# A change to a kernel

A Trainium2 kernel in raw Bass. Each change is traced through the code before it is run; then its result is given, and at the end why.

## The inputs

From the reference program:

~~~python
kernel_name = 'mk_gnn_resnorm_d4_gnn_r32_2a4489'
~~~

The reference program's inputs, by name, type and shape:

~~~text
x: float32 [3125, 64]
src: int32 [103125]
dst: int32 [103125]
edge_attr_64: float32 [103125, 64]
edge_type_8: int32 [103125]
edge_weight1: float32 [103125, 1]
L0_gnn_weight: float32 [8, 64, 64]
L0_gnn_h_bias: float32 [64]
L0_gnn_loop_weight: float32 [64, 64]
L1_gnn_W: float32 [64, 64]
L1_gnn_b: float32 [64]
L1_gnn_gamma: float32 [64]
L1_gnn_beta: float32 [64]
L3_gnn_W1: float32 [64, 64]
L3_gnn_b1: float32 [64]
L3_gnn_W2: float32 [64, 64]
L3_gnn_b2: float32 [64]
L3_gnn_linear_coef: float32 [64, 1]
~~~

## The kernel

This version passes the check below. Parts that the changes do not touch are left out, as marked.

~~~python
import concourse.bass as bass
from concourse import mybir
N = 3125
F = 64
E = 103125
R = 8
P = 128
NT = -(-N // P)
TAIL = N - (NT - 1) * P
J = 15
BE = P * J
NB = -(-E // BE)
assert NB % 2 == 0
LAST = E - BE
REPEATED = ((NB - 1) * BE - LAST) // J
# ... lines 16 to 19 left out
PAIRS = [(0, 1, 2), (3, 4, 5), (6, 7)]
TRIO = 3
TRIOS = J // TRIO
# ... lines 23 to 28 stand in the diff
ALU = mybir.AluOpType
ACT = mybir.ActivationFunctionType
AX = mybir.AxisListType.X
GNN0, GNN1, GNN2, GNN3 = range(4)
def build(nc, A, out):
    def sb(name, shape, dt=F32):
        return nc.alloc_sbuf_tensor(name, list(shape), dt)
    def sem(name):
        return nc.alloc_semaphore(name)
    table = [nc.dram_tensor("table_typed", (N * R, F), F32, kind="Internal").ap(),
# ... lines 39 to 45 stand in the diff
    iota_row = sb("iota_row", [P, P])
    iota_tile = sb("iota_tile", [P, NT])
    row_no = sb("row_no", [P, 1])
    ident = sb("ident", [P, P])
    ones = sb("ones", [P, P])
    zero_mat = sb("zero_mat", [P, P])
    src_i = sb("src_i", [P, NB * J], I32)
    dst_i = sb("dst_i", [P, NB * J], I32)
    type_i = sb("type_i", [P, NB * J], I32)
    typed_i = sb("typed_i", [P, NB * J], I32)
# ... lines 56 to 64 left out
    earlier = sb("earlier", [P, NB * J])
    inside = earlier
    scat_i = sb("scat_i", [P, NB * J], I32)
    first_f = sb("first_f", [1, NB])
    first = sb("first", [P, NB])
    win_i = sb("win_i", [P, NB], I32)
    win_t = sb("win_t", [P, NB], I32)
    win_lo = sb("win_lo", [P, NB])
# ... lines 73 to 79 stand in the diff
    xc = sb("xc", [P, NT, F])
    tmp = sb("tmp", [P, NT, F])
    agg = sb("agg", [P, NT, W1])
    seed = sb("seed", [P, NT, W1])
    stat = sb("stat", [P, NT])
# ... lines 85 to 92 stand in the diff
    g_bias = sb("g_bias", [P, F])
    gamma = sb("gamma", [P, F])
    beta = sb("beta", [P, F])
# ... lines 96 to 98 left out
    mlp_b2 = sb("mlp_b2", [P, F])
    coef = sb("coef", [P, F])
    idx = sb("idx", [P, 2, J], I32)
# ... lines 102 to 104 left out
    far_idx = sb("far_idx", [P, 2, J], I32)
    attn = sb("attn", [P, 2, J])
    weighted = sb("weighted", [P, J, W1])
    ends_row = [sb(f"ends_row{s}", [4, BE], BF16) for s in range(2)]
    take_src = sb("take_src", [4, P], BF16)
# ... lines 110 to 124 stand in the diff
    spread = [sb(f"spread{s}", [P, SLOT_ROWS, W1]) for s in range(2)]
    spread_hot = sb("spread_hot", [P, 2, P])
# ... lines 127 to 133 stand in the diff
    far_x = [halves[0][:, s * J * F:(s + 1) * J * F].rearrange("p (j f) -> p j f", f=F) for s in range(2)]
    parts = [a[:, 0:3 * J * W1 // 2 + 1].bitcast(BF16)[:, 0:3 * J * W1].rearrange("p (k j f) -> p k j f", k=3, f=W1)
             for a in (halves[1], seed[:, :, :].rearrange("p t f -> p (t f)"))]
# ... lines 137 to 141 left out
    sums = [nc.alloc_psum_tensor(f"sums{g}", [P, 512], F32) for g in range(4)]
    bank_t = nc.alloc_psum_tensor("bank_t", [P, 512], F32)
    bank_h = nc.alloc_psum_tensor("bank_h", [P, 512], F32)
    wide = [nc.alloc_psum_tensor(f"wide{g}", [P, 512], F32) for g in range(2)]
    part = [bank_t[:, 384:384 + W1], bank_h[:, 384:384 + W1]]
    degs = wide[0][:, 0:NT]
    src_in, dst_in, x_in, wts_in, w_in = sem("src_in"), sem("dst_in"), sem("x_in"), sem("wts_in"), sem("w_in")
# ... lines 149 to 168 stand in the diff
    out_done = sem("out_done")
    src_hot_ready = sem("src_hot_ready")
# ... lines 171 to 173 left out
    ends_loaded = sem("ends_loaded")
    ends_cast = sem("ends_cast")
    ends_out = sem("ends_out")
    cleared = sem("cleared")
    landed = [sem("landed0"), sem("landed1")]
    scatter_ready = sem("scatter_ready")
    pool_seen = sem("pool_seen")
# ... lines 181 to 183 left out
    parts_out = sem("parts_out")
    final_in = sem("final_in")
    class Sems:
        def __init__(self, way):
            self.rows_in = [sem(f"{way}_rows_in{s}") for s in range(2)]
            self.idx_staged = sem(f"{way}_idx_staged")
# ... lines 190 to 192 left out
    class SumSems(Sems):
        def __init__(self, way):
            super().__init__(way)
            self.main_done = sem(f"{way}_main_done")
# ... lines 197 to 200 left out
    class AttendSems(Sems):
        def __init__(self, way):
            super().__init__(way)
            self.windowed = True
            self.win_in = [sem(f"{way}_win_in{s}") for s in range(2)]
# ... lines 206 to 223 left out
    near, far, attend = SumSems("near"), SumSems("far"), AttendSems("attend")
# ... lines 225 to 228 left out
    def casts_of(S):
        return TRIOS if S is near or not S.windowed else 2 * TRIOS
    finals = [t[:, :, :] for t in spread]
    for big in (*whole, *halves):
# ... lines 233 to 238 stand in the diff
                body(i, False)
            body(NB // 2 - 1, True)
        else:
            with eng.Fori(0, NB // 2) as i:
                body(i, False)
# ... lines 244 to 255 left out
    with nc.Block() as block:
        @block.sync
        def _(sp):
            flat_w = A["edge_weight1"].rearrange("e o -> (e o)")
            for t, a, s in ((src_i, A["src"], src_in), (type_i, A["edge_type_8"], src_in),
                            (dst_i, A["dst"], dst_in)):
                sp.dma_start(t[:, 0:(NB - 1) * J].rearrange("p (b j) -> p b j", j=J), edges(a)).then_inc(s, 16)
                sp.dma_start(t[:, (NB - 1) * J:], a[LAST:E].rearrange("(p j) -> p j", j=J)).then_inc(s, 16)
# ... lines 264 to 284 stand in the diff
                    sp.dma_start(ends_row[s][:, :], ends[:, bass.ds(2 * i + s, 1), :].rearrange("r b e -> r (b e)"))\
# ... lines 286 to 305 stand in the diff
                def body(i, last):
                    load(i, 0, i * (2 * BE))
# ... lines 308 to 320 stand in the diff
            sp.wait_ge(out_done, 32)
        @block.gpsimd
        def _(pool):
            pool.iota(iota_row[:, :], pattern=[[1, P]], base=0, channel_multiplier=0,
                      allow_small_or_imprecise_dtypes=True).then_inc(consts, 1)
            pool.iota(iota_tile[:, :], pattern=[[1, NT]], base=0, channel_multiplier=0,
                      allow_small_or_imprecise_dtypes=True).then_inc(consts, 1)
# ... lines 328 to 378 stand in the diff
                if layer == GNN0:
                    pool.wait_ge(flag_ready, 1)
                pool.wait_ge(near.main_done, SLOTS + (layer + 1) * NB)
                far_way(pool, lambda: gathers(layer, far, layer * NB))
# ... lines 383 to 398 stand in the diff
                            in_offset=bass.IndirectOffsetOnAxis(ap=far_idx[:, s, j:j + 1], axis=0)).then_inc(S.rows_in[s], 16)
# ... lines 400 to 408 stand in the diff
                            pool.sem_inc(pool_seen, 1)
                            if q == 0 and not last:
                                fetch(s, v + 2)
                            pool.wait_ge(landed[n % 2], i * (16 * TRIO * TRIOS) + 16 * TRIO * (n // 2 + 1))
                            pool.sem_inc(pool_seen, 1)
                            if q == 1:
                                pool.sem_inc(S.blocks_in, 1)
                            for k in range(TRIO):
                                j = q * TRIO + k
                                pool.indirect_dma_start(
                                    out=scattered[n % 2][k][:, :],
                                    out_offset=bass.IndirectOffsetOnAxis(ap=idx[:, s, j:j + 1], axis=0),
                                    in_=rows[s][:, j, :], in_offset=None, compute_op=ALU.add).then_inc(landed[n % 2], 16)
                pool.sem_inc(S.blocks_in, 1)
                fetch(0, 0)
                fetch(1, 1)
# ... lines 425 to 431 stand in the diff
            act.dma_start(x[:, 0:NT - 1, :], A["x"][0:(NT - 1) * P, :].rearrange("(t p) f -> p t f", p=P))\
# ... lines 433 to 443 stand in the diff
            for h in range(2):
                q = slice(h * F, (h + 1) * F)
                act.dma_start(mlp1[q, q], A["L3_gnn_W1"]).then_inc(wts_in, 16)
                act.dma_start(mlp2[q, q], A["L3_gnn_W2"]).then_inc(wts_in, 16)
                act.dma_start(mlp_b1[q, :], A["L3_gnn_b1"].rearrange("(f o) -> f o", o=1)).then_inc(wts_in, 16)
            def copy_transposed(base):
# ... lines 450 to 471 stand in the diff
                def transposed(v, u):
                    n = len(PAIRS[u]) * P
                    act.wait_ge(S.t_ready, 3 * v + u + 1)
                    act.activation(eaT[u][:, 0:n], bank_t[:, 0:n], ACT.Copy).then_inc(S.t_copied, 1)
# ... lines 476 to 481 left out
                def weighted_part(v, s, k):
                    act.wait_ge(S.part_ready, 2 * v + k + 1)
                    act.activation(parts[s][:, k, :, :], weighted[:, :, :], ACT.Copy).then_inc(S.part_cast, 1)
                def body(i, last):
                    for s in range(2):
                        v = 2 * i + s
                        ahead = not (last and s == 1)
                        if ahead:
                            transposed(v + 1, 0)
                            hidden(v + 1, 0)
                        act.wait_ge(S.logit_ready, v + 1)
                        act.activation(attn[:, s, :], logit[:, s, :], ACT.Exp).then_inc(S.attn_ready, 1)
                        if ahead:
                            transposed(v + 1, 1)
                        weighted_part(v, s, 0)
                        if ahead:
                            hidden(v + 1, 1)
                            transposed(v + 1, 2)
                        weighted_part(v, s, 1)
# ... lines 501 to 506 stand in the diff
                                           sums[2 + (s + q) % 2][:, 0:TRIO * W1].rearrange("p (j f) -> p j f", f=W1),
                                           ACT.Copy).then_inc(S.seen_copied, 1)
                for u in range(len(PAIRS)):
# ... lines 510 to 520 stand in the diff
        @block.tensor
        def _(pe):
            pe.sem_inc(near.main_done, SLOTS)
            pe.sem_inc(near.merged, SLOTS)
            pe.sem_inc(far.merged, FAR_SLOTS)
            pe.sem_inc(src_hot_used, SLOTS)
            pe.sem_inc(attend.unit_done, SLOTS * len(PAIRS))
            pe.sem_inc(near.broadcast, SLOTS * TRIOS)
            def transpose_nodes(base):
                for g in range(-(-NT // 4)):
                    if g >= 2:
                        pe.wait_ge(tr_copied, base + g - 1)
                    for k in range(min(4, NT - 4 * g)):
                        last = pe.transpose((bank_t, bank_h)[g % 2][0:F, k * P:(k + 1) * P], x[:, 4 * g + k, :], ident[:, :])
                    last.then_inc(tr_done, 1)
            def start_sums(lhsT):
                for g, (t0, t1) in enumerate(BANK_TILES):
                    for t in range(t0, t1):
                        lhs, rhs = lhsT(t)
                        pe.matmul(sums[g][:, (t - t0) * W1:(t - t0 + 1) * W1], lhs, rhs,
                                  start=(t == t0), stop=True, skip_group_check=True)
            def merge(slot, done):
                for g, (t0, t1) in enumerate(BANK_TILES):
                    last = pe.matmul(sums[g][:, 0:(t1 - t0) * W1], spread_hot[:, slot, :],
                                     spread[slot][:, t0:t1, :].rearrange("p t f -> p (t f)"),
                                     start=False, stop=True, skip_group_check=True)
                last.then_inc(done, 1)
            def unit_transpose(S, v, k, s, u):
# ... lines 549 to 551 left out
                for c, q in enumerate(PAIRS[u]):
                    at = min(2 * q, J - 2) * F
                    last = pe.transpose(bank_t[:, c * P:(c + 1) * P], ea[s][:, at:at + P], ident[:, :])
                last.then_inc(S.t_ready, 1)
# ... lines 556 to 562 left out
            def unit_out(S, v, u):
# ... lines 564 to 566 left out
                for c, q in enumerate(PAIRS[u]):
                    at = min(2 * q, J - 2) * F
                    last = pe.matmul(wide[at // 512][:, at % 512:at % 512 + P], hidT[u][:, c * P:(c + 1) * P],
# ... lines 570 to 581 left out
                def body(i, last):
                    for s in range(2):
                        v = 2 * i + s
                        if layer == GNN1:
                            pe.wait_ge(src_hot_ready, v + 1)
                            for j in range(J):
                                mm = pe.matmul(degs, src_hot[s][:, j, :], src_tile[s][:, j, :],
                                               start=False, stop=True, skip_group_check=True)
                            mm.then_inc(src_hot_used, 1)
                        pe.wait_ge(S.hot_ready, v0 + v + 1)
                        pe.wait_ge(S.rows_in[s], (i + v0 // 2) * (16 * J) + 16 * J)
                        for j in range(J):
                            mm = pe.matmul(part[s], hot[s][:, j, :], rows[s][:, j, :], start=(j == 0), stop=(j == J - 1))
                        mm.then_inc(S.main_done, 1)
                        if layer == GNN0:
                            for n in (0, 1):
                                broadcast(S, v, i, s, n, take_src, wide)
                        pe.wait_ge(S.spread_ready, v0 + v + 1)
                        merge(s, S.merged)
                        if layer == GNN0:
                            for n in range(2, TRIOS):
                                broadcast(S, v, i, s, n, take_src, wide)
                blocks(pe, body, False)
            def far_blocks(v0):
                def body(i, last):
                    for s in range(2):
                        for j in range(J):
                            pe.wait_ge(far.spread_ready, (v0 + 2 * i + s) * J + j + 1)
                            merge((s + j) % 2, far.merged)
                blocks(pe, body, False)
            def attend_blocks(S):
# ... lines 613 to 630 left out
                def sum_same(v, s, after):
                    pe.wait_ge(S.weighted, v + 1)
                    pe.wait_ge(S.compared, after + SLOTS)
                    for q in range(TRIOS):
                        pe.wait_ge(S.seen_copied, v * TRIOS + q + 1)
                        for k in range(TRIO):
                            j = q * TRIO + k
                            for p in range(3):
                                mm = pe.matmul(sums[2 + (s + q) % 2][:, k * W1:(k + 1) * W1], src_same[s][:, j, :],
                                               parts[s][:, p, j, :], start=(p == 0), stop=(p == 2))
                        mm.then_inc(S.seen, 1)
                def body(i, last):
                    for s in range(2):
# ... lines 644 to 650 left out
                        def src(*trios):
                            for q in trios:
                                cast(v, i, s, of_dst + q)
                        def dst(*trios):
# ... lines 655 to 681 left out
                pe.sem_inc(S.broadcast, SLOTS * casts_of(S))
# ... lines 683 to 686 left out
                for n in range(of_dst):
                    cast(0, 0, 0, n)
# ... lines 689 to 710 stand in the diff
            for g in range(-(-NT // 4)):
# ... lines 712 to 718 stand in the diff
            pe.matmul(degs, zero_mat[:, :], iota_tile[:, :], start=True, stop=True, skip_group_check=True)
            start_sums(lambda t: (ident[:, :], seed[:, t, :]))
            near_blocks(GNN1, NB)
# ... lines 722 to 729 left out
        def _(dve):
            steps = [0]
            def step(ins):
                steps[0] += 1
                ins.then_inc(dve_step, 1)
                dve.wait_ge(dve_step, steps[0])
# ... lines 736 to 740 left out
            def inverse_root(a):
                roots[0] += 1
                step(dve.reciprocal(a[:, :], a[:, :]))
                dve.sem_inc(root_in, 1)
# ... lines 745 to 754 left out
            def read_sums(layer, all_near):
                dve.wait_ge(near.merged, SLOTS + all_near)
                far_way(dve, lambda: far_blocks(layer, layer * NB))
                for g, (t0, t1) in enumerate(BANK_TILES):
                    last = dve.tensor_copy(agg[:, t0:t1, :], sums[g][:, 0:(t1 - t0) * W1].rearrange("p (t f) -> p t f", f=W1))
# ... lines 760 to 836 left out
            def near_blocks(layer, v0):
# ... lines 838 to 844 left out
                def body(i, last):
                    for s in range(2):
# ... lines 847 to 859 left out
                        dve.tensor_tensor(spread[s][:, 0:NT, :], part[s].unsqueeze(1).to_broadcast([P, NT, W1]),
                                          win_mask[:, bass.ds(v, 1), :].rearrange("p b t -> p (b t)").unsqueeze(2)
                                          .to_broadcast([P, NT, W1]), ALU.mult).then_inc(S.spread_ready, 1)
                        if layer == GNN0:
                            for n in range(TRIOS):
                                dve.wait_ge(S.broadcast, TRIOS * (v + SLOTS) + n + 1)
                                for k in range(TRIO):
                                    c = v * J + n * TRIO + k
                                    mm = dve.scalar_tensor_tensor(
                                        same[s][:, n * TRIO + k, :], bank_of(wide, s, n, S)[:, k * P:(k + 1) * P], src_f[:, bass.ds(c, 1)],
                                        before[:, :], ALU.is_equal, ALU.mult, accum_out=earlier[:, bass.ds(c, 1)])
                                mm.then_inc(S.compared, 1)
                one_hots(0, 0)
                blocks(dve, body, True)
            def far_blocks(layer, v0):
                S = far
                def body(i, last):
                    for s in range(2):
                        v = 2 * i + s
                        dve.wait_ge(S.rows_in[s], (i + v0 // 2) * (16 * J) + 16 * J)
                        for j in range(J):
                            q = (s + j) % 2
                            g = (v0 + v) * J + j
                            dve.wait_ge(S.merged, g + FAR_SLOTS - 1)
                            dve.tensor_scalar(far_mask[:, q, :], iota_tile[:, :], far_hi[:, bass.ds(v * J + j, 1)],
                                              None, ALU.is_equal).then_inc(S.mask_done, 1)
                            one_hot(spread_hot[:, q, :], iota_row[:, :], far_lo[:, bass.ds(v * J + j, 1)],
                                    edge_scale(layer, s, j, v * J + j))
                            dve.wait_ge(S.mask_done, g + 1)
                            dve.tensor_tensor(spread[q][:, 0:NT, :],
                                              rows[s][:, j, :].unsqueeze(1).to_broadcast([P, NT, W1]),
                                              far_mask[:, q, :].unsqueeze(2).to_broadcast([P, NT, W1]), ALU.mult)\
                               .then_inc(S.spread_ready, 1)
                blocks(dve, body, False)
                dve.wait_ge(S.merged, FAR_SLOTS + (v0 + NB) * J)
            dve.sem_inc(attend.msg_done, 1)
            dve.sem_inc(attend.mlp_copied, 1)
            dve.sem_inc(attend.t_copied, 1)
            dve.sem_inc(attend.seen_copied, SLOTS)
            for S in (near, attend):
                dve.sem_inc(S.compared, SLOTS)
            dve.sem_inc(prod_used, 2)
# ... lines 902 to 906 left out
            dve.memset(spread[0][:, :, :], 0.0).then_inc(cleared, 1)
            for s in range(2):
                dve.memset(rows[s][:, :, F:W1], 1.0)
                dve.memset(msg[s][:, :, F:W1], 1.0)
# ... lines 911 to 940 stand in the diff
                                   dst_i[:, :].rearrange("p (b j) -> p b j", j=J), per_block, ALU.subtract))
# ... lines 942 to 948 stand in the diff
                                   win_hi[:, :].unsqueeze(2).to_broadcast([P, NB, NT]), ALU.is_equal))
            step(dve.tensor_scalar(inside[:, :], rel[:, :], 0.0, None, ALU.is_ge))
            step(dve.tensor_scalar(outside[:, :], rel[:, :], float(WINDOW), None, ALU.is_lt))
            step(dve.tensor_tensor(inside[:, :], inside[:, :], outside[:, :], ALU.mult))
            step(dve.tensor_scalar(outside[:, :], inside[:, :], -1.0, 1.0, ALU.mult, ALU.add))
# ... lines 954 to 959 stand in the diff
            step(dve.memset(rel[0:REPEATED, (NB - 1) * J:], -1.0))
            step(dve.tensor_single_scalar(tmp_i[:, :], dst_i[:, :], P - 1, ALU.bitwise_and))
# ... lines 962 to 969 left out
            step(dve.tensor_single_scalar(tmp_i[:, :], src_i[:, :], 7, ALU.arith_shift_right))
            step(dve.tensor_copy(src_hi[:, :], tmp_i[:, :]))
            step(dve.tensor_copy(src_f[:, :], src_i[:, :]))
# ... lines 973 to 982 stand in the diff
            layer_norm(tmp[:, :, :], x[:, :, :])
            dve.sem_inc(x_ready, 1)
            step(dve.tensor_scalar(stat[:, :], agg[:, :, F], 1.0, None, ALU.add))
# ... lines 986 to 997 left out
            dve.sem_inc(scatter_ready, 1)
            step(dve.memset(seed[:, :, F:W1], 1.0))
            for g in range(-(-NT // 4)):
                n = min(4, NT - 4 * g)
                dve.wait_ge(prod_done, NT + g + 1)
                dve.tensor_tensor(seed[:, 4 * g:4 * g + n, 0:F], wide[g % 2][:, 0:n * F].rearrange("p (t f) -> p t f", f=F),
                                  dinv[:, 4 * g:4 * g + n].unsqueeze(2).to_broadcast([P, n, F]), ALU.mult)\
                   .then_inc(prod_used, 1)
            dve.wait_ge(prod_used, 2 + NT + -(-NT // 4))
            dve.sem_inc(table_ready, 1)
            dve.sem_inc(seed_ready, 1)
# ... lines 1009 to 1016 left out
            dve.sem_inc(gelu_in, 1)
# ... lines 1018 to 1024 left out
            dve.sem_inc(table_ready, 1)
            dve.sem_inc(seed_ready, 1)
# ... lines 1027 to 1033 left out
            dve.sem_inc(table_ready, 1)
            dve.sem_inc(seed_ready, 1)
            dve.wait_ge(hi_ready, 1)
            step(dve.tensor_tensor(tmp[:, :, :], x[:, :, :], x_parts[:, :, 0, :], ALU.subtract))
            dve.sem_inc(rest_ready, 1)
            dve.wait_ge(mid_ready, 1)
# ... lines 1040 to 1046 stand in the diff
                step(dve.tensor_tensor(finals[k - 1][:, 0:NT, :], finals[k - 1][:, 0:NT, :], finals[k][:, 0:NT, :], ALU.add))
            step(dve.tensor_tensor(finals[0][:, 0:NT, :], finals[0][:, 0:NT, :], finals[2][:, 0:NT, :], ALU.add))
            step(dve.tensor_tensor(agg[:, :, :], finals[0][:, 0:NT, :], finals[4][:, 0:NT, :], ALU.add))
# ... lines 1050 to 1057 left out
            dve.sem_inc(table_ready, 1)
# ... lines 1059 to 1061 left out
def kernel(**inputs):
# ... lines 1063 to 1066 left out
    arrays, A = {}, {}
    for name in INPUTS:
        a = np.ascontiguousarray(inputs[name])
        arrays["in_" + name] = a
        A[name] = nc.dram_tensor("in_" + name, a.shape, mybir.dt.from_np(a.dtype), kind="ExternalInput").ap()
# ... lines 1072 to 1075 left out
~~~

## The check

Each version is built for the chip and then run in the instruction-level simulator with its race detector on. The run must end, and the outputs must be finite and agree with the reference within bounds. A version can fail by a data race, a semaphore race, a deadlock, NaN or inf, wrong values, a read of memory that it has not written, or a refusal by the build. The simulator fills memory that was never written with NaN and refuses most reads of bytes that still belong to an earlier tile. The race detector takes semaphore waits and drains, with what follows from them, as order. Queue order serves between TensorE's matmuls and transposes, except in the row-tile case below; on another engine it does not order a compute instruction's write after an earlier compute instruction's read, whatever the distance. It also counts as data races, when nothing orders them, two engines on one PSUM bank and 32-partition quadrant, reads included; two matmuls from different row tiles of one tiling mode into one bank and quadrant; and two Pool instructions in which different Q7 cores both read or both write the same 16 partitions, the cores being counted from each operand's start partition. A wait on an engine's compute instruction covers its earlier compute instructions. Most reads of SBUF or PSUM bytes last written under another tensor's name are refused, padding included.

## Change 1, to the kernel above

~~~diff
--- before.py
+++ after.py
@@ -23,6 +23,8 @@
 assert TRIOS % 2 == 1
 SLOT_ROWS = NT + 1
 EPS = 1e-5
+STAGE_TILES = 3
+STAGES = -(-NT // STAGE_TILES)
 F32 = mybir.dt.float32
 BF16 = mybir.dt.bfloat16
 I32 = mybir.dt.int32
@@ -39,7 +41,8 @@
              nc.dram_tensor("table_gcn", (N, F), F32, kind="Internal").ap(),
              nc.dram_tensor("table_sym", (N, F), F32, kind="Internal").ap(),
              nc.dram_tensor("table_attn", (N, F), F32, kind="Internal").ap()]
-    table_parts = nc.dram_tensor("table_parts", (N, 3 * F), BF16, kind="Internal").ap()
+    table_parts = nc.dram_tensor("table_parts", ((NT + 1) * P, 3 * F), BF16,
+                                 kind="Internal").ap()
     scattered = [[nc.dram_tensor(f"scattered{g}_{k}", (P * SLOT_ROWS, W1), F32, kind="Internal").ap()
                   for k in range(TRIO)] for g in range(2)]
     ends = nc.dram_tensor("ends", (4, NB, BE), BF16, kind="Internal").ap()
@@ -73,7 +76,6 @@
     win_hi = sb("win_hi", [P, NB])
     win_mask = sb("win_mask", [P, NB, NT])
     win_f = sb("win_f", [P, NB])
-    win_row = sb("win_row", [P, NB], I32)
     any_col = sb("any_col", [P, 1])
     any_i = sb("any_i", [1, 1], I32)
     x = sb("x", [P, NT, F])
@@ -85,8 +87,7 @@
     stat2 = sb("stat2", [P, NT])
     dinv = sb("dinv", [P, NT])
     deg_out = sb("deg_out", [P, NT])
-    stage = sb("stage", [P, 2, R * F])
-    w_types = sb("w_types", [F, R, F])
+    w_types = sb("w_types", [F + 1, R, F])
     w_loop = sb("w_loop", [F, W1])
     w_gcn = sb("w_gcn", [F, F])
     h_bias = sb("h_bias", [P, F])
@@ -110,15 +111,13 @@
     take_dst = sb("take_dst", [4, P], BF16)
     before = sb("before", [P, P])
     win_x = [sb(f"win_x{s}", [P, 3 * F], BF16) for s in range(2)]
-    win_idx = sb("win_idx", [P, 2], I32)
     whole = [h[:, :, :].rearrange("p j e -> p (j e)") for h in hot]
-    ends_i, last_i = (whole[0][r, :].bitcast(I32) for r in (slice(0, NB - 1), slice(64, 65)))
-    ends_f, last_f = ends_i.bitcast(F32), last_i.bitcast(F32)
-    ends_a, last_a = (whole[1][r, 0:BE // 2].bitcast(BF16) for r in (slice(0, NB - 1), slice(64, 65)))
-    ends_b, last_b = (whole[1][r, BE // 2:BE].bitcast(BF16) for r in (slice(0, NB - 1), slice(64, 65)))
+    ends_i = whole[0][0:NB, :].bitcast(I32)
+    ends_ab = [whole[1][0:NB, k * BE // 2:(k + 1) * BE // 2].bitcast(BF16) for k in range(2)]
     logit = sb("logit", [P, 2, J])
     prod = sb("prod", [P, J, F])
     mlp_out = [sb(f"mlp_out{s}", [P, J, F]) for s in range(2)]
+    repeated = [m[0:1, :, :].rearrange("p j f -> p (j f)").bitcast(BF16)[:, 0:REPEATED * J] for m in mlp_out]
     ea = [sb(f"ea{s}", [P, J * F]) for s in range(2)]
     eaT = [sb(f"eaT{u}", [P, 3 * P]) for u in range(3)]
     hidT = [sb(f"hidT{u}", [P, 3 * P]) for u in range(3)]
@@ -127,7 +126,8 @@
     far_mask = sb("far_mask", [P, 2, NT])
     shared = sb("shared", [P, 2 * J * P])
     halves = [shared[:, s * J * P:(s + 1) * J * P] for s in range(2)]
-    xT = shared[0:F, 0:NT * P]
+    xT = shared[0:F + 1, 0:NT * P]
+    stage = [a[:, :, :].rearrange("p t f -> p (t f)")[:, 0:STAGE_TILES * R * F] for a in (tmp, agg, seed, xc, spread[1])]
     x_parts = shared[:, 0:NT * 3 * F // 2].bitcast(BF16).rearrange("p (t k f) -> p t k f", k=3, f=F)
     dst_hot = [halves[0][:, s * J * P // 2:(s + 1) * J * P // 2].bitcast(BF16).rearrange("p (j e) -> p j e", e=P)
                for s in range(2)]
@@ -149,20 +149,20 @@
     consts = sem("consts")
     zeroed = sem("zeroed")
     dve_step = sem("dve_step")
-    pool_copied = sem("pool_copied")
     first_cast = sem("first_cast")
     first_bc = sem("first_bc")
     any_sum = sem("any_sum")
     any_col_ready = sem("any_col_ready")
     flag_ready = sem("flag_ready")
-    prep_ready = sem("prep_ready")
     idx0_ready = sem("idx0_ready")
     x_ready = sem("x_ready")
     tr_done = sem("tr_done")
     tr_copied = sem("tr_copied")
     prod_done = sem("prod_done")
     prod_used = sem("prod_used")
-    stage_out = [sem("stage_out0"), sem("stage_out1")]
+    stage_out = [sem(f"stage_out{g}") for g in range(len(stage))]
+    types_in = sem("types_in")
+    bias_ready = sem("bias_ready")
     seed_ready = sem("seed_ready")
     table_ready = sem("table_ready")
     table_out = sem("table_out")
@@ -233,6 +233,8 @@
         finals.append(big[:, 0:SLOT_ROWS * W1].rearrange("p (t f) -> p t f", f=W1))
     def edges(a):
         return a[0:(NB - 1) * BE].rearrange("(b p j) -> p b j", p=P, j=J)
+    def index_of(layer):
+        return typed_i if layer == GNN0 else src_i
     def blocks(eng, body, peel):
         if peel:
             with eng.Fori(0, NB // 2 - 1) as i:
@@ -264,21 +266,16 @@
             sp.dma_start(weight[:, 0:(NB - 1) * J].rearrange("p (b j) -> p b j", j=J), edges(flat_w))\
               .then_inc(w_in, 16)
             sp.dma_start(weight[:, (NB - 1) * J:], flat_w[LAST:E].rearrange("(p j) -> p j", j=J)).then_inc(w_in, 16)
-            for r, name in ((0, "src"), (2, "dst")):
-                if r:
-                    sp.wait_ge(ends_cast, 8)
-                sp.dma_start(ends_i[:, :], A[name][0:(NB - 1) * BE].rearrange("(b e) -> b e", e=BE)).then_inc(ends_loaded, 16)
-                sp.dma_start(last_i[:, :], A[name][LAST:E].rearrange("(o e) -> o e", o=1)).then_inc(ends_loaded, 16)
-                sp.wait_ge(ends_cast, 8 * (r // 2) + 8)
-                for k, (most, last) in enumerate(((ends_a, last_a), (ends_b, last_b))):
-                    sp.dma_start(ends[r + k, 0:NB - 1, :], most[:, :]).then_inc(ends_out, 16)
-                    sp.dma_start(ends[r + k, NB - 1:NB, :], last[:, :]).then_inc(ends_out, 16)
-            for t in range(NT):
-                n = P if t < NT - 1 else TAIL
-                sp.wait_ge(table_ready, t + 1)
-                sp.dma_start(table[GNN0][t * P * R:(t * P + n) * R, :].rearrange("(p r) f -> p (r f)", r=R),
-                             stage[0:n, t % 2, :]).then_inc(stage_out[t % 2], 16)
-            sp.wait_ge(ends_out, 16 * 8)
+            for g in range(STAGES):
+                t0, t1 = g * STAGE_TILES, min(NT, (g + 1) * STAGE_TILES)
+                n = P if t1 < NT else TAIL
+                assert n == P or t1 - t0 == 1
+                sp.wait_ge(prod_used, 2 + t1)
+                sp.dma_start(table[GNN0][t0 * P * R:(t0 * P + (t1 - t0 - 1) * P + n) * R, :]
+                             .rearrange("(t p r) f -> p t (r f)", p=n, r=R),
+                             stage[g % len(stage)][0:n, 0:(t1 - t0) * R * F].rearrange("p (t q) -> p t q", q=R * F))\
+                  .then_inc(stage_out[g % len(stage)], 16)
+            sp.wait_ge(ends_out, 16 * 12)
             def ends_load(i, last):
                 for s in range(2):
                     sp.wait_ge(near.broadcast, TRIOS * (2 * i + s) + TRIOS)
@@ -286,20 +283,24 @@
                       .then_inc(near.ends_in[s], 16)
             blocks(sp, ends_load, False)
             for layer, source in ((GNN1, seed), (GNN2, seed), (GNN3, x)):
-                sp.wait_ge(table_ready, NT + layer)
+                sp.wait_ge(table_ready, layer)
                 sp.dma_start(table[layer][0:(NT - 1) * P, :].rearrange("(t p) f -> p t f", p=P),
                              source[:, 0:NT - 1, 0:F]).then_inc(table_out, 16)
                 sp.dma_start(table[layer][(NT - 1) * P:N, :], source[0:TAIL, NT - 1, 0:F]).then_inc(table_out, 16)
             sp.wait_ge(parts_ready, 1)
             sp.dma_start(table_parts[0:(NT - 1) * P, :].rearrange("(t p) f -> p t f", p=P),
                          x_parts[:, 0:NT - 1, :, :].rearrange("p t k f -> p t (k f)")).then_inc(parts_out, 16)
-            sp.dma_start(table_parts[(NT - 1) * P:N, :],
-                         x_parts[0:TAIL, NT - 1, :, :].rearrange("p k f -> p (k f)")).then_inc(parts_out, 16)
+            for t in (NT - 1, NT):
+                sp.dma_start(table_parts[t * P:(t + 1) * P, :],
+                             x_parts[:, NT - 1, :, :].rearrange("p k f -> p (k f)")).then_inc(parts_out, 16)
             def attributes(S):
                 def load(i, s, start):
                     sp.wait_ge(S.broadcast, casts_of(S) * (2 * i + s) + casts_of(S))
                     sp.dma_start(ends_row[s][:, :], ends[:, bass.ds(2 * i + s, 1), :].rearrange("r b e -> r (b e)"))\
                       .then_inc(S.ends_in[s], 16)
+                    if S.windowed:
+                        first_node = sp.value_load(win_i[0:1, bass.ds(2 * i + s, 1)], min_val=0, max_val=N - 1)
+                        sp.dma_start(win_x[s][:, :], table_parts[bass.ds(first_node, P), :]).then_inc(S.win_in[s], 16)
                     sp.wait_ge(S.unit_done, 3 * (2 * i + s) + 3)
                     sp.dma_start(ea[s][:, :], A["edge_attr_64"][bass.ds(start, BE), :]
                                  .rearrange("(p j) f -> p (j f)", j=J)).then_inc(S.ea_in[s], 16)
@@ -308,13 +309,14 @@
                     load(i, 1, LAST if last else i * (2 * BE) + BE)
                 blocks(sp, body, True)
             sp.wait_ge(flag_ready, 1)
+            sp.wait_ge(parts_out, 48)
             attend_way(sp, attributes)
             for g in range(2):
                 sp.wait_ge(landed[g], 16 * TRIO * (1 + NB * TRIOS // 2))
                 for k in range(TRIO):
                     sp.dma_start(finals[g * TRIO + k].rearrange("p t f -> p (t f)"),
                                  scattered[g][k].rearrange("(p t) f -> p (t f)", p=P)).then_inc(final_in, 16)
-            sp.wait_ge(table_ready, NT + 4)
+            sp.wait_ge(table_ready, 4)
             sp.dma_start(out[0:(NT - 1) * P, :].rearrange("(t p) f -> p t f", p=P), x[:, 0:NT - 1, :])\
               .then_inc(out_done, 16)
             sp.dma_start(out[(NT - 1) * P:N, :], x[0:TAIL, NT - 1, :]).then_inc(out_done, 16)
@@ -328,51 +330,46 @@
             pool.iota(row_no[:, :], pattern=[[0, 1]], base=0, channel_multiplier=1,
                       allow_small_or_imprecise_dtypes=True).then_inc(consts, 1)
             def gathers(layer, S, v0):
-                index = typed_i if layer == GNN0 else src_i
                 def body(i, last):
                     for s in range(2):
                         v = 2 * i + s
                         if S is near:
-                            pool.wait_ge(S.main_done, v0 + v + 1)
+                            pool.wait_ge(S.idx_staged, v0 + v + 1)
+                            pool.sem_inc(pool_seen, 1)
                         else:
                             pool.wait_ge(S.merged, (v0 + v) * J + J)
-                        pool.tensor_copy(idx[:, s, :], index[:, bass.ds(v * J, J)]).then_inc(S.idx_staged, 1)
-                        pool.wait_ge(S.idx_staged, 1)
-                        pool.sem_clear(S.idx_staged)
+                            pool.tensor_copy(idx[:, s, :], index_of(layer)[:, bass.ds(v * J, J)]).then_inc(S.idx_staged, 1)
+                            pool.wait_ge(S.idx_staged, 1)
+                            pool.sem_clear(S.idx_staged)
                         for j in range(J):
                             pool.indirect_dma_start(
                                 out=rows[s][:, j, 0:F], out_offset=None, in_=table[layer][:, :],
                                 in_offset=bass.IndirectOffsetOnAxis(ap=idx[:, s, j:j + 1], axis=0),
                             ).then_inc(S.rows_in[s], 16)
                 blocks(pool, body, False)
-            pool.wait_ge(consts, 3)
-            for n in range(2):
-                pool.wait_ge(ends_loaded, 32 * (n + 1))
+            for n, name in enumerate(("src", "dst")):
                 if n:
-                    pool.wait_ge(ends_out, 16 * 4)
-                at = 8 * n
-                for i_, f_, a_, b_ in ((ends_i, ends_f, ends_a, ends_b), (last_i, last_f, last_a, last_b)):
-                    pool.tensor_copy(f_[:, :], i_[:, :]).then_inc(ends_cast, 1)
-                    pool.wait_ge(ends_cast, at + 1)
-                    pool.tensor_copy(a_[:, :], f_[:, :]).then_inc(ends_cast, 1)
-                    pool.wait_ge(ends_cast, at + 2)
-                    pool.tensor_tensor(b_[:, :], f_[:, :], a_[:, :], ALU.subtract).then_inc(ends_cast, 1)
-                    pool.wait_ge(ends_cast, at + 3)
-                    at += 3
-                pool.memset(last_a[:, 0:REPEATED * J], -1.0).then_inc(ends_cast, 1)
-                pool.wait_ge(ends_cast, at + 1)
-                pool.memset(last_b[:, 0:REPEATED * J], 0.0).then_inc(ends_cast, 1)
-                pool.wait_ge(ends_cast, at + 2)
-            pool.wait_ge(cleared, 1)
-            for g in range(2):
-                for k in range(TRIO):
-                    pool.dma_start(scattered[g][k].rearrange("(p t) f -> p (t f)", p=P),
-                                   spread[0][:, :, :].rearrange("p t f -> p (t f)")).then_inc(landed[g], 16)
+                    pool.wait_ge(ends_cast, 1)
+                pool.dma_start(ends_i[0:NB - 1, :], A[name][0:(NB - 1) * BE].rearrange("(b e) -> b e", e=BE))\
+                    .then_inc(ends_loaded, 16)
+                pool.dma_start(ends_i[NB - 1:NB, :], A[name][LAST:E].rearrange("(o e) -> o e", o=1)).then_inc(ends_loaded, 16)
+                if n == 0:
+                    pool.wait_ge(cleared, 1)
+                    for g in range(2):
+                        for k in range(TRIO):
+                            pool.dma_start(scattered[g][k].rearrange("(p t) f -> p (t f)", p=P),
+                                           spread[0][:, :, :].rearrange("p t f -> p (t f)")).then_inc(landed[g], 16)
+                pool.wait_ge(ends_cast, n + 1)
+                for k in range(2):
+                    row = ends[2 * n + k]
+                    pool.dma_start(row[0:NB - 1, :], ends_ab[k][0:NB - 1, :]).then_inc(ends_out, 16)
+                    pool.dma_start(row[NB - 1:NB, REPEATED * J:], ends_ab[k][NB - 1:NB, REPEATED * J:]).then_inc(ends_out, 16)
+                    pool.dma_start(row[NB - 1:NB, 0:REPEATED * J], repeated[k]).then_inc(ends_out, 16)
             pool.wait_ge(idx0_ready, 1)
             for layer in range(3):
                 if layer == GNN0:
-                    pool.wait_ge(stage_out[0], 16 * ((NT + 1) // 2))
-                    pool.wait_ge(stage_out[1], 16 * (NT // 2))
+                    for g in range(len(stage)):
+                        pool.wait_ge(stage_out[g], 16 * (1 + (STAGES - 1 - g) // len(stage)))
                 else:
                     pool.wait_ge(table_out, 32 * layer)
                 gathers(layer, near, layer * NB)
@@ -383,16 +380,10 @@
             def scatters(S):
                 def fetch(s, v):
                     if S.windowed:
-                        pool.tensor_copy(win_idx[:, s:s + 1], win_row[:, bass.ds(v, 1)]).then_inc(S.idx_staged, 1)
-                    else:
-                        pool.tensor_copy(far_idx[:, s, :], dst_i[:, bass.ds(v * J, J)]).then_inc(S.idx_staged, 1)
+                        return
+                    pool.tensor_copy(far_idx[:, s, :], dst_i[:, bass.ds(v * J, J)]).then_inc(S.idx_staged, 1)
                     pool.wait_ge(S.idx_staged, 1)
                     pool.sem_clear(S.idx_staged)
-                    if S.windowed:
-                        pool.indirect_dma_start(
-                            out=win_x[s][:, :], out_offset=None, in_=table_parts[:, :],
-                            in_offset=bass.IndirectOffsetOnAxis(ap=win_idx[:, s:s + 1], axis=0)).then_inc(S.win_in[s], 16)
-                        return
                     for j in range(J):
                         pool.indirect_dma_start(
                             out=far_x[s][:, j, :], out_offset=None, in_=table[GNN3][:, :],
@@ -400,9 +391,6 @@
                 def body(i, last):
                     for s in range(2):
                         v = 2 * i + s
-                        pool.tensor_copy(idx[:, s, :], scat_i[:, bass.ds(v * J, J)]).then_inc(S.idx_staged, 1)
-                        pool.wait_ge(S.idx_staged, 1)
-                        pool.sem_clear(S.idx_staged)
                         for q in range(TRIOS):
                             n = s * TRIOS + q
                             pool.wait_ge(S.seen_copied, v * TRIOS + q + 1 + SLOTS)
@@ -425,7 +413,7 @@
                 blocks(pool, body, True)
             pool.wait_ge(scatter_ready, 1)
             pool.wait_ge(table_out, 32 * GNN3)
-            pool.wait_ge(parts_out, 32)
+            pool.wait_ge(parts_out, 48)
             attend_way(pool, scatters)
         @block.scalar
         def _(act):
@@ -433,11 +421,11 @@
                .then_inc(x_in, 16)
             act.wait_ge(zeroed, 1)
             act.dma_start(x[0:TAIL, NT - 1, :], A["x"][(NT - 1) * P:N, :]).then_inc(x_in, 16)
-            act.dma_start(w_types[:, :, :], A["L0_gnn_weight"].rearrange("r i o -> i r o")).then_inc(wts_in, 16)
-            act.dma_start(w_loop[:, 0:F], A["L0_gnn_loop_weight"]).then_inc(wts_in, 16)
+            act.dma_start(w_types[0:F, :, :], A["L0_gnn_weight"].rearrange("r i o -> i r o")).then_inc(types_in, 16)
+            act.dma_start(h_bias[:, :], A["L0_gnn_h_bias"].partition_broadcast(P)).then_inc(types_in, 16)
+            act.dma_start(w_loop[:, 0:F], A["L0_gnn_loop_weight"]).then_inc(types_in, 16)
             act.dma_start(w_gcn[:, :], A["L1_gnn_W"]).then_inc(wts_in, 16)
-            for t, name in ((h_bias, "L0_gnn_h_bias"), (g_bias, "L1_gnn_b"), (gamma, "L1_gnn_gamma"),
-                            (beta, "L1_gnn_beta"), (mlp_b2, "L3_gnn_b2")):
+            for t, name in ((g_bias, "L1_gnn_b"), (gamma, "L1_gnn_gamma"), (beta, "L1_gnn_beta"), (mlp_b2, "L3_gnn_b2")):
                 act.dma_start(t[:, :], A[name].partition_broadcast(P)).then_inc(wts_in, 16)
             act.dma_start(coef[:, :], A["L3_gnn_linear_coef"].rearrange("f o -> (f o)").partition_broadcast(P))\
                .then_inc(wts_in, 16)
@@ -450,22 +438,40 @@
                 for g in range(-(-NT // 4)):
                     n = min(4, NT - 4 * g) * P
                     act.wait_ge(tr_done, base + g + 1)
-                    act.activation(xT[:, 4 * g * P:4 * g * P + n], (bank_t, bank_h)[g % 2][0:F, 0:n], ACT.Copy)\
+                    act.activation(xT[0:F, 4 * g * P:4 * g * P + n], (bank_t, bank_h)[g % 2][0:F, 0:n], ACT.Copy)\
                        .then_inc(tr_copied, 1)
             roots = [0]
             def root(a):
                 roots[0] += 1
                 act.wait_ge(root_in, roots[0])
                 act.activation(a[:, :], a[:, :], ACT.Sqrt).then_inc(root_done, 1)
+            def stage_idx(layer):
+                def body(i, last):
+                    for s in range(2):
+                        v = 2 * i + s
+                        act.wait_ge(near.main_done, layer * NB + v + 1)
+                        act.activation(idx[:, s, :], index_of(layer)[:, bass.ds(v * J, J)], ACT.Copy).then_inc(near.idx_staged, 1)
+                blocks(act, body, False)
             copy_transposed(0)
+            for t in range(NT):
+                g = t // STAGE_TILES
+                act.wait_ge(prod_done, t + 1)
+                if t % STAGE_TILES == 0 and g >= len(stage):
+                    act.wait_ge(stage_out[g % len(stage)], 16 * (g // len(stage)))
+                act.activation(stage[g % len(stage)][:, t % STAGE_TILES * R * F:(t % STAGE_TILES + 1) * R * F],
+                               wide[t % 2][:, :], ACT.Copy).then_inc(prod_used, 1)
+            act.wait_ge(idx0_ready, 1)
+            stage_idx(GNN0)
             root(stat2)
             copy_transposed(-(-NT // 4))
             root(dinv)
+            stage_idx(GNN1)
             root(stat2)
             act.wait_ge(gelu_in, 1)
             act.activation(xc[:, :, :], tmp[:, :, :], ACT.Gelu).then_inc(gelu_done, 1)
             root(stat2)
             root(stat)
+            stage_idx(GNN2)
             root(stat)
             root(stat2)
             def mlp(S):
@@ -501,6 +507,7 @@
                         if ahead:
                             hidden(v + 1, 2)
                         act.wait_ge(S.blocks_in, v + 1)
+                        act.activation(idx[:, s, :], scat_i[:, bass.ds(v * J, J)], ACT.Copy)
                         for q in range(TRIOS):
                             act.wait_ge(S.seen, v * TRIOS + q + 1)
                             act.activation(rows[s][:, q * TRIO:(q + 1) * TRIO, :],
@@ -510,11 +517,11 @@
                     transposed(0, u)
                     hidden(0, u)
                 blocks(act, body, True)
-            act.wait_ge(table_ready, NT + GNN3)
+            act.wait_ge(table_ready, GNN3)
             act.activation(x_parts[:, :, 0, :], x[:, :, :], ACT.Copy).then_inc(hi_ready, 1)
             act.wait_ge(rest_ready, 1)
             act.activation(x_parts[:, :, 1, :], tmp[:, :, :], ACT.Copy).then_inc(mid_ready, 1)
-            act.wait_ge(wts_in, 16 * 15)
+            act.wait_ge(wts_in, 16 * 12)
             act.wait_ge(flag_ready, 1)
             attend_way(act, mlp)
             root(stat2)
@@ -689,22 +696,26 @@
                 for q in range(TRIOS):
                     take(0, 0, 0, q)
                 blocks(pe, body, True)
+            pe.wait_ge(x_in, 32)
             pe.wait_ge(x_ready, 1)
             transpose_nodes(0)
-            pe.wait_ge(wts_in, 16 * 15)
+            pe.wait_ge(first_cast, 1)
+            pe.matmul(sums[0][:, 0:NB], ones[0:1, :], first_f[0:1, :], start=True, stop=True).then_inc(first_bc, 1)
+            pe.wait_ge(types_in, 48)
+            pe.wait_ge(bias_ready, 1)
             pe.wait_ge(tr_copied, -(-NT // 4))
             for t in range(NT):
                 pe.wait_ge(prod_used, t + 1)
                 pe.matmul(wide[t % 2][:, :], xT[:, t * P:(t + 1) * P], w_types[:, :, :].rearrange("i r o -> i (r o)"),
                           start=True, stop=True).then_inc(prod_done, 1)
-            start_sums(lambda t: (xT[:, t * P:(t + 1) * P], w_loop[:, :]))
-            pe.wait_ge(first_cast, 1)
-            pe.matmul(wide[0][:, 0:NB], ones[0:1, :], first_f[0:1, :], start=True, stop=True).then_inc(first_bc, 1)
             pe.wait_ge(any_col_ready, 1)
-            pe.matmul(wide[1][0:1, 0:1], any_col[:, 0:1], ones[:, 0:1], start=True, stop=True).then_inc(any_sum, 1)
+            pe.matmul(sums[1][0:1, 0:1], any_col[:, 0:1], ones[:, 0:1], start=True, stop=True).then_inc(any_sum, 1)
             pe.wait_ge(flag_ready, 1)
+            start_sums(lambda t: (xT[0:F, t * P:(t + 1) * P], w_loop[:, :]))
+            pe.wait_ge(prod_used, 2 + NT)
             near_blocks(GNN0, 0)
             far_way(pe, lambda: far_blocks(0))
+            pe.wait_ge(wts_in, 16 * 12)
             pe.wait_ge(x_ready, 2)
             transpose_nodes(-(-NT // 4))
             pe.wait_ge(tr_copied, 2 * -(-NT // 4))
@@ -712,7 +723,7 @@
                 pe.wait_ge(prod_used, NT + g + 1)
                 for k in range(min(4, NT - 4 * g)):
                     t = 4 * g + k
-                    mm = pe.matmul(wide[g % 2][:, k * F:(k + 1) * F], xT[:, t * P:(t + 1) * P], w_gcn[:, :],
+                    mm = pe.matmul(wide[g % 2][:, k * F:(k + 1) * F], xT[0:F, t * P:(t + 1) * P], w_gcn[:, :],
                                    start=True, stop=True)
                 mm.then_inc(prod_done, 1)
             pe.wait_ge(seed_ready, 1)
@@ -911,30 +922,30 @@
             step(dve.memset(ones[:, :], 1.0))
             dve.wait_ge(consts, 3)
             step(dve.tensor_scalar(ident[:, :], iota_row[:, :], row_no[:, 0:1], None, ALU.is_equal))
+            dve.sem_inc(x_ready, 1)
+            dve.memset(xT[F:F + 1, :], 1.0)
+            dve.memset(repeated[0], -1.0)
+            step(dve.memset(repeated[1], 0.0))
             step(dve.tensor_scalar(before[:, :], iota_row[:, :], row_no[:, 0:1], None, ALU.is_lt))
             step(dve.tensor_scalar(take_dst[:, :], ones[0:4, :], row_no[0:4, 0:1], 2.0, ALU.mult, ALU.is_ge))
             step(dve.tensor_scalar(take_src[:, :], ones[0:4, :], row_no[0:4, 0:1], 2.0, ALU.mult, ALU.is_lt))
             dve.wait_ge(src_in, 64)
             step(dve.tensor_scalar(tmp_i[:, :], src_i[:, :], float(R), None, ALU.mult))
             dve.tensor_tensor(typed_i[:, :], tmp_i[:, :], type_i[:, :], ALU.add).then_inc(idx0_ready, 1)
-            dve.wait_ge(x_in, 32)
-            dve.wait_ge(idx0_ready, 1)
-            dve.sem_inc(x_ready, 1)
-            dve.wait_ge(wts_in, 16 * 15)
-            for t in range(NT):
-                dve.wait_ge(prod_done, t + 1)
-                if t >= 2:
-                    dve.wait_ge(stage_out[t % 2], 16 * (t // 2))
-                dve.tensor_tensor(stage[:, t % 2, :].rearrange("p (r f) -> p r f", f=F),
-                                  wide[t % 2][:, :].rearrange("p (r f) -> p r f", f=F),
-                                  h_bias[:, :].unsqueeze(1).to_broadcast([P, R, F]), ALU.add).then_inc(prod_used, 1)
-                dve.wait_ge(prod_used, t + 3)
-                dve.sem_inc(table_ready, 1)
+            dve.wait_ge(types_in, 48)
+            dve.tensor_copy(w_types[F:F + 1, :, :], h_bias[F:F + 1, :].unsqueeze(1).to_broadcast([1, R, F])).then_inc(bias_ready, 1)
+            def cast_ends(n):
+                dve.wait_ge(ends_loaded, 32 * (n + 1))
+                if n:
+                    dve.wait_ge(ends_out, 16 * 6 * n)
+                step(dve.tensor_copy(ends_ab[0], ends_i))
+                dve.tensor_tensor(ends_ab[1], ends_i, ends_ab[0], ALU.subtract).then_inc(ends_cast, 1)
             dve.wait_ge(dst_in, 32)
             step(dve.tensor_copy(first_f[0:1, :], dst_i[0:1, :].rearrange("p (b j) -> p b j", j=J)[:, :, 0]))
             dve.sem_inc(first_cast, 1)
+            cast_ends(0)
             dve.wait_ge(first_bc, 1)
-            step(dve.tensor_copy(first[:, :], wide[0][:, 0:NB]))
+            step(dve.tensor_copy(first[:, :], sums[0][:, 0:NB]))
             step(dve.tensor_scalar(win_i[:, :], first[:, :], row_no[:, 0:1], None, ALU.add))
             per_block = first[:, :].unsqueeze(2).to_broadcast([P, NB, J])
             step(dve.tensor_tensor(rel[:, :].rearrange("p (b j) -> p b j", j=J),
@@ -942,7 +953,6 @@
             step(dve.tensor_single_scalar(win_t[:, :], win_i[:, :], P - 1, ALU.bitwise_and))
             step(dve.tensor_copy(win_lo[:, :], win_t[:, :]))
             step(dve.tensor_copy(win_f[:, :], win_i[:, :]))
-            step(dve.tensor_scalar(win_row[:, :], win_i[:, :], float(N - 1), None, ALU.min))
             step(dve.tensor_single_scalar(win_t[:, :], win_i[:, :], 7, ALU.arith_shift_right))
             step(dve.tensor_copy(win_hi[:, :], win_t[:, :]))
             step(dve.tensor_tensor(win_mask[:, :, :], iota_tile[:, :].unsqueeze(1).to_broadcast([P, NB, NT]),
@@ -954,6 +964,7 @@
             step(dve.memset(outside[0:REPEATED, (NB - 1) * J:], 0.0))
             step(dve.tensor_reduce(any_col[:, :], outside[:, :], axis=AX, op=ALU.add))
             dve.sem_inc(any_col_ready, 1)
+            cast_ends(1)
             step(dve.tensor_scalar(rel[:, :], rel[:, :], 1.0, None, ALU.add))
             step(dve.tensor_tensor(rel[:, :], rel[:, :], inside[:, :], ALU.mult))
             step(dve.tensor_scalar(rel[:, :], rel[:, :], -1.0, None, ALU.add))
@@ -973,10 +984,12 @@
             step(dve.memset(src_f[0:REPEATED, (NB - 1) * J:], -1.0))
             step(dve.memset(src_hi[0:REPEATED, (NB - 1) * J:], -1.0))
             dve.wait_ge(any_sum, 1)
-            step(dve.tensor_copy(any_i[0:1, :], wide[1][0:1, 0:1]))
+            step(dve.tensor_copy(any_i[0:1, :], sums[1][0:1, 0:1]))
             dve.sem_inc(flag_ready, 1)
             dve.wait_ge(w_in, 32)
-            dve.wait_ge(ends_out, 16 * 8)
+            dve.wait_ge(wts_in, 16 * 12)
+            dve.wait_ge(x_in, 32)
+            dve.wait_ge(ends_out, 16 * 12)
             near_blocks(GNN0, 0)
             read_sums(GNN0, NB)
             step(dve.tensor_tensor(tmp[:, :, :], x[:, :, :], agg[:, :, 0:F], ALU.add))
@@ -1040,7 +1053,7 @@
             step(dve.tensor_tensor(x_parts[:, :, 2, :], tmp[:, :, :], x_parts[:, :, 1, :], ALU.subtract))
             dve.sem_inc(parts_ready, 1)
             dve.wait_ge(table_out, 64)
-            dve.wait_ge(parts_out, 32)
+            dve.wait_ge(parts_out, 48)
             attend_way(dve, attend_blocks)
             dve.wait_ge(final_in, 16 * 2 * TRIO)
             for k in (1, 3, 5):
~~~

### Trace

1. Inventory.
- `STAGE_TILES = 3`, so `STAGES` = 9. `table_parts` grows to 26*128 = 3328 rows. `win_row`, `win_idx` and the old `stage` go.
- `w_types` and `xT` gain partition 64. `stage` becomes views of tmp, agg, seed, xc, spread[1].
- `ends_i`, `ends_ab` and `repeated` live in hot[0], hot[1] and mlp_out. Semaphores: `types_in`, `bias_ready`, five `stage_out`.
- SP: table stores by three tiles, `table_ready` renumbered, a register-addressed load of `win_x`.
- Pool: ends loads and stores; near and scatter idx copies leave.
- ACT: evacuates `wide` into stage, writes `idx`, new DMA counts.
- PE: first_bc in sums[0], any_sum in sums[1], K = 65 products.
- DVE: bias row, `cast_ends`, moved waits.

2. Constants. NT = 25, TAIL = 53, BE = 1920, NB = 54, LAST = 101205, REPEATED = 555/15 = 37. Stage needs 1536 floats; tmp and xc have 1600, agg and seed 1625, spread[1] 1690. Three old buffers go and nothing comparable is added, so space is no question.

3. Does PE start on complete inputs? `x_ready` 1 now follows ident only, but PE has `pe.wait_ge(x_in, 32)`, and the tail load waits on `zeroed`. Row 64 of `xT` is memset before the copy that increments `bias_ready`, on the same engine, so the wait covers both. ACT writes only `xT[0:F]`. `types_in` collects w_types, h_bias, w_loop: 48. `wts_in` collects 1+4+1+6 = 12. Partition 64 is a legal start, and h_bias is read there too. The row of ones adds the bias once per type column, as the removed add did.

4. Product loop. t = 0 and 1 pass on DVE's two preliminary increments. t = 2 needs 3, so ACT has copied product 0 out of wide[0]. t = 24 needs 25, so 23 copies (0..22) are done. No bank is shared at once. Stage g = 5 (t = 15) waits stage_out[0] >= 16, and g = 8 waits stage_out[3] >= 16. SP waits `2 + t1`: 5, 8, ..., 27. Rows: g = 0 stores 0..3071; g = 8 stores from 24576 to (3072+53)*8 = 25000, exactly N*R. Pool waits 32 for buffers 0..3 and `1 + 4//5` = 1, so 16, for buffer 4. All stores are covered.
Can different increments meet a prod_used wait? ACT's first increment needs prod_done, which needs DVE's preliminary one. SP's 5 needs three copies after both. DVE's own later increments need prod_done past NT, so the order is fixed.

5. Reuse of stage memory. spread[1] is next written from `part[1]`, whose product needs gathers that Pool issues after all stage_out waits. agg, tmp and seed are written after the merges. Row 25 of spread[1] is not read before its final load. The DVE wait before reading part[s] is in lines left out, as before the change. The clearing DMAs that read `spread[0]` remain and only move earlier.

6. PSUM moves. first_bc writes sums[0]; DVE copies it in a step before flag_ready. any_sum writes sums[1][0:1], read in a step just before flag_ready. `start_sums` comes after `pe.wait_ge(flag_ready, 1)` and its `start=(t == t0)` resets each bank. `pe.wait_ge(prod_used, 2 + NT)` frees wide for the broadcasts.

7. Start-up cycle? DVE reaches first_cast after src_in 64, types_in 48, dst_in 32, all DMAs that wait for at most `zeroed`, raised by an earlier DVE memset. PE sends first_bc before the products. cast_ends(0) needs Pool's first loads, which wait for nothing. Pool then waits `cleared` (a DVE memset far earlier) and ends_cast 1. The second load follows ends_cast 1; cast_ends(1) waits ends_loaded 64 and ends_out 96, which are the six stores of n = 0. Then ends_cast 2 releases the last six: 192 = 16*12. No cycle. The second load overwrites ends_i after the subtract that read it. `repeated` is memset before any ends_cast, giving -1 and 0 over 555 elements, and the other store starts at element 555. bf16 high plus residual of a value up to 3124 is exact.

8. Short DVE hazards: the un-stepped read of `tmp_i` into typed_i is followed by the first_f step, whose wait covers it before tmp_i is rewritten. `typed_i` reaches ACT through idx0_ready.

9. ACT staging of near idx. v = 0 and 1 pass on SLOTS. v = 2 waits main_done 3, so block 0 has finished, its gathers landed, and idx[0] and rows[0] are free. Last, v = 53 waits 54, hence blocks 0..51. Pool waits `idx_staged` >= v0+v+1, never clears the near semaphore, and inherits the main_done order. Far gathers in between start after main_done for all blocks; ACT's next layer sits behind a root that DVE requests later. Where DVE asks for each later root is partly left out; the printed root order matches its layers as far as can be seen. Values stay under 25000, exact in ScalarE's fp32.

10. ACT write of idx for scatters, which has no increment. Pool's q = 0 wait is seen_copied >= 5v+3, two of them preliminary, so ACT's 5v+1-th copy is done, and it follows the idx copy. Against old reads: blocks_in >= v+1 comes from q = 1 of block v-1, after landed waits that cover trios 3 and 4 of block v-2. Block v-2 used the same idx[s]. Closed.

11. Window load. win_i[0, b] = first[b]+0; SP has waited flag_ready, after win_i was written. Highest row read is 3124+127 = 3251 < 3328. Tiles 24 and 25 are both stored from all 128 partitions, so every row read has been written; 48 is waited for by SP, Pool and DVE. Is padding finite? x padding begins at zero and the contractions through ident and the transposes already include those partitions; a zero degree could give inf, but the clamp, if needed, is in lines left out. Padding NaN would already spread through a seed contraction, as 0*NaN. The one-hot ignores finite padding.

12. Overwrite of win_x[s]. SP waits broadcast >= casts*(v+1), with two blocks preliminary, so all casts of v-2 are done. Destination casts come first, then takes, then the source casts in the block's body: `for q in range(TRIOS): take(0, 0, 0, q)` precedes `blocks(pe, body, True)`. The last source cast of v-2 therefore follows its takes, if the hidden body keeps that pattern. The load shares its wait with ends_row, which the same block's casts need first, so it adds no cycle. win_in still rises once per block.

13. Weighing. No fault follows from the printed lines. The riskiest new access is the load of `win_x` from unclamped rows: `for t in (NT - 1, NT)` fills them and the broadcast wait frees the buffer. Residual doubt lies in padding values and the hidden PE order. The forecast is a pass.

Verdict before the run: it passes the check (chance of passing: 77 in 100).

### Result

The version passed the check.

## Why change 1 passed

A near version failed with a data race:

~~~text
PsumBankConflict: PSUM bank conflict (core 0): PE WRITE(wide0) and the earlier Activation READ(wide0) both use PSUM bank 6, partitions 0-31, and nothing orders them: the earlier instruction is Activation instruction #25 and engine PE is only synchronized with Activation instructions through #24.
Prior Instruction I-2017 : ACT Activation wait:S[prod_done]>=1 out=[dt.float32@tmp_set:[[1600, 128], [1, 512]]] in=[dt.float32@wide0_set:[[512, 128], [1, 512]], 0, 1, 0] func=ActivationFunctionType.Copy  update:S[staged]++1
[cut]
~~~

From that version to this one:

~~~diff
--- before.py
+++ after.py
@@ -161,5 +161,4 @@
     prod_done = sem("prod_done")
     prod_used = sem("prod_used")
-    staged = sem("staged")
     stage_out = [sem(f"stage_out{g}") for g in range(len(stage))]
     types_in = sem("types_in")
@@ -272,5 +271,5 @@
                 n = P if t1 < NT else TAIL
                 assert n == P or t1 - t0 == 1
-                sp.wait_ge(staged, t1)
+                sp.wait_ge(prod_used, 2 + t1)
                 sp.dma_start(table[GNN0][t0 * P * R:(t0 * P + (t1 - t0 - 1) * P + n) * R, :]
                              .rearrange("(t p r) f -> p t (r f)", p=n, r=R),
@@ -461,6 +460,5 @@
                     act.wait_ge(stage_out[g % len(stage)], 16 * (g // len(stage)))
                 act.activation(stage[g % len(stage)][:, t % STAGE_TILES * R * F:(t % STAGE_TILES + 1) * R * F],
-                               wide[t % 2][:, :], ACT.Copy).then_inc(staged, 1)
-                act.sem_inc(prod_used, 1)
+                               wide[t % 2][:, :], ACT.Copy).then_inc(prod_used, 1)
             act.wait_ge(idx0_ready, 1)
             stage_idx(GNN0)
@@ -718,4 +716,5 @@
             near_blocks(GNN0, 0)
             far_way(pe, lambda: far_blocks(0))
+            pe.wait_ge(wts_in, 16 * 12)
             pe.wait_ge(x_ready, 2)
             transpose_nodes(-(-NT // 4))
@@ -989,4 +988,6 @@
             dve.sem_inc(flag_ready, 1)
             dve.wait_ge(w_in, 32)
+            dve.wait_ge(wts_in, 16 * 12)
+            dve.wait_ge(x_in, 32)
             dve.wait_ge(ends_out, 16 * 12)
             near_blocks(GNN0, 0)
~~~

The easiest place to break was the new hand-over of `wide[t % 2]` from ACT to PE. The code keeps it with `wide[t % 2][:, :], ACT.Copy).then_inc(prod_used, 1)`: the increment PE waits for belongs to the read itself. PE's `pe.wait_ge(prod_used, t + 1)` at t = 2 needs 3. DVE gives 2, so the third comes only when the copy of product 0 has completed.

The near version attached `staged` to the copy and raised `prod_used` by a separate `act.sem_inc(prod_used, 1)`. Its message names Activation instruction #25, which waits `S[prod_done]>=1`, reads wide0, writes tmp and updates `staged`: the copy of product 0. PE was synchronized only through #24. The PE write is not printed in full; likely it is product 2, the next one into wide0.

The deciding rule is the PSUM page's: an increment on a sequencer-only instruction other than a drain, with no wait or drain before it that covers the compute instruction, is no completion signal, while one attached to the engine instruction is. The page shows this for a nop; the message shows the checker treats `sem_inc` alike. Unordered sharing of one bank and quadrant by two engines is a conflict under the check, and a collision under that page when both access it at once. SP's old wait on `staged` was itself tied to the copies. The added `wts_in` and `x_in` waits do not bear on this message.

The trace in hindsight. The forecast was right. Step 4 decided it: 3 minus DVE's 2 leaves one ACT increment, and t = 24 leaves 23. It claimed that ACT "has copied product 0" without saying that this holds only because the increment sits on the activation, the exact point where the near version failed. Step 13 ranked the `win_x` load as riskiest instead.

The recount agrees: 9 stages, final row 25000, `wts_in` 12 transfers, `ends_out` 192, highest window row 3251 of 3328.

Steps 5, 9, 11 and 12 leaned on left-out lines: the guard of `part[s]`, the later root requests, padding values, the body's cast order. The pass settles those doubts for the simulator; the chip was not run.

To carry over. When PSUM evacuation moves to another engine, check that the semaphore freeing the bank is incremented by the reading instruction itself or a later compute instruction of that engine, not by a separate `sem_inc` after it with no wait or drain covering the read, besides counting its values.
